# Graph block: GCN aggregation, linear attention with MLP, top-1 mixture of experts

A Trainium2 kernel in Tile, and a series of changes to it. Each change is traced through the code, then its result is given.

The kernel sorts 200,000 edges by destination block into tiles of 128 slots on VectorE, scatters them to `elist` by indirect DMA, and counts degrees with one-hot matmuls into `deg_ps`. Loop `pa` normalizes the nodes, forms the linear-attention sums and writes scaled node features to both `acc` and `g_dram`; loop `pb` finishes attention and its MLP in `qx`. The aggregation loop gathers 128 rows of `g_dram` per edge tile, multiplies them by a one-hot `oh` on TensorE into a PSUM tile `ps`, and adds `ps` into the block of `acc` that `bkt` names. Loop `pc` and the routing code then choose one expert per node under a capacity, and the expert and output loops run through `xbuf` and `ybuf` in DRAM. Slots come from tile pools with tracked accesses, and `tc.manual_schedule` fixes the DVE order in the aggregation loop only.

## The inputs

The reference program's inputs, by name, type and shape:

~~~text
x: float32 [6250, 256]
src: int32 [200000]
dst: int32 [200000]
L0_gnn_W: float32 [256, 256]
L0_gnn_b: float32 [256]
L0_mix_Wqkv: float32 [768, 256]
L0_mix_ln1_g: float32 [256]
L0_mix_ln1_b: float32 [256]
L0_mix_W1: float32 [256, 256]
L0_mix_b1: float32 [256]
L0_mix_W2: float32 [256, 256]
L0_mix_b2: float32 [256]
L0_mix_ln2_g: float32 [256]
L0_mix_ln2_b: float32 [256]
L0_ffn_gate_w: float32 [256, 8]
L0_ffn_gate_b: float32 [8]
L0_ffn_w1: float32 [8, 256, 1024]
L0_ffn_b1: float32 [8, 1024]
L0_ffn_w2: float32 [8, 1024, 256]
L0_ffn_b2: float32 [8, 256]
~~~

## The kernel

This version passes the check below.

~~~python
from contextlib import ExitStack
import concourse.bass as bass
import concourse.tile as tile
from concourse import mybir
from concourse._compat import with_exitstack
F32 = mybir.dt.float32
BF16 = mybir.dt.bfloat16
I32 = mybir.dt.int32
U16 = mybir.dt.uint16
AF = mybir.ActivationFunctionType
OP = mybir.AluOpType
AX = mybir.AxisListType
PSUM = bass.MemoryType.PSUM
DRAM = bass.MemoryType.DRAM
P = 128
N_NODES = 6250
N_EDGES = 200000
D = 256
NB = 49
TAIL = N_NODES - (NB - 1) * P
EP = 125
EC = N_EDGES // EP
ECH = 400
DCH = 64
NT = (N_EDGES + NB * (P - 1)) // P
N_EXP = 8
DFF = 1024
CAP = 977
SLOTS = N_EXP * CAP
NCT = (CAP + P - 1) // P
EPS = 1e-5
FAR = 1.0e6
@with_exitstack
def graph_block_kernel(
    ctx: ExitStack,
    tc: tile.TileContext,
    x, src, dst, gnn_w, gnn_b, wqkv_t, ln1_g, ln1_b, w1_t, b1_c, w2_t, b2, ln2_g, ln2_b,
    gate_w, gate_b, fw1, fb1_c, fw2, fb2, out,
):
    nc = tc.nc
    V = nc.vector
    groups = [(t, 4) for t in range(0, NB - 1, 4)] + [(NB - 1, 1)]
    def rows(t):
        return P if t < NB - 1 else TAIL
    def node_rows(ap, t0, n):
        r = rows(t0)
        return ap[t0 * P:t0 * P + n * r, :].rearrange("(t p) d -> p t d", p=r)
    const = ctx.enter_context(tc.tile_pool(name="const", bufs=1))
    keep = ctx.enter_context(tc.tile_pool(name="keep", bufs=1))
    dram = ctx.enter_context(tc.tile_pool(name="dram", bufs=1, space=DRAM))
    jp = const.tile([P, P], I32, name="jp")
    nc.gpsimd.iota(jp, pattern=[[1, P]], base=0, channel_multiplier=-1)
    rowf = const.tile([P, P], F32, name="rowf")
    nc.gpsimd.iota(rowf, pattern=[[1, P]], base=0, channel_multiplier=0,
                   allow_small_or_imprecise_dtypes=True)
    ident = const.tile([P, P], F32, name="ident")
    V.tensor_scalar(ident, jp, 0.0, None, op0=OP.is_equal)
    before = const.tile([P, P], F32, name="before")
    V.tensor_scalar(before, jp, 0.0, None, op0=OP.is_gt)
    upto = const.tile([P, P], F32, name="upto")
    V.tensor_scalar(upto, jp, 0.0, None, op0=OP.is_ge)
    ones = const.tile([P, P], F32, name="ones")
    V.memset(ones, 1.0)
    zeros = const.tile([P, D], F32, name="zeros")
    V.memset(zeros, 0.0)
    hv = const.tile([P, 4, 32], F32, name="hv")
    nc.gpsimd.iota(hv, pattern=[[-32, 4], [0, 32]], base=0, channel_multiplier=1,
                   allow_small_or_imprecise_dtypes=True)
    hmask = const.tile([P, 4, 32], F32, name="hmask")
    V.tensor_scalar(hmask, hv, 0.0, None, op0=OP.is_ge)
    V.scalar_tensor_tensor(hmask, hv, 31.0, hmask, op0=OP.is_le, op1=OP.mult)
    valid = const.tile([P, NB], F32, name="valid")
    nc.gpsimd.iota(valid, pattern=[[P, NB]], base=0, channel_multiplier=1,
                   allow_small_or_imprecise_dtypes=True)
    V.tensor_scalar(valid, valid, float(N_NODES) - 0.5, None, op0=OP.is_lt)
    iota8 = const.tile([P, N_EXP], F32, name="iota8")
    nc.gpsimd.iota(iota8, pattern=[[1, N_EXP]], base=0, channel_multiplier=0,
                   allow_small_or_imprecise_dtypes=True)
    iota8p = const.tile([P, N_EXP], F32, name="iota8p")
    V.tensor_scalar(iota8p, iota8, float(N_EXP), None, op0=OP.add)
    elist = dram.tile([P * NT, 2], I32, name="elist")
    g_dram = dram.tile([N_NODES + 1, D], F32, name="g_dram")
    xbuf = dram.tile([SLOTS, D], F32, name="xbuf")
    ybuf = dram.tile([SLOTS, D], F32, name="ybuf")
    acc = keep.tile([P, NB, D], F32, name="acc")
    mv = keep.tile([P, NB, 2], F32, name="mv")
    rstd = keep.tile([P, NB], F32, name="rstd")
    dinv = keep.tile([P, NB], F32, name="dinv")
    kvb = keep.tile([P, 2, 132], F32, name="kvb")
    lgt = keep.tile([P, NB, N_EXP], F32, name="lgt")
    coef = keep.tile([P, NB], F32, name="coef")
    put = keep.tile([P, NB], I32, name="put")
    get = keep.tile([P, NB], I32, name="get")
    def rsqrt(pool, o, v, shape, name):
        s = pool.tile(shape, F32, name=f"rs_s{name}", tag=f"rs_s{name}")
        nc.scalar.activation(s, v, AF.Sqrt)
        r = pool.tile(shape, F32, name=f"rs_r{name}", tag=f"rs_r{name}")
        V.reciprocal(r, s)
        V.tensor_mul(s, r, r)
        V.tensor_mul(s, s, v)
        V.tensor_scalar(s, s, -0.5, 1.5, op0=OP.mult, op1=OP.add)
        V.tensor_mul(o, r, s)
    def norm_stats(pool, s, r, n, name):
        m = pool.tile([P, 4, 2], F32, name=f"m{name}", tag=f"m{name}")
        for i in range(n):
            six = pool.tile([P, 6], F32, name=f"six{name}", tag=f"six{name}")
            V.bn_stats(six[:r], s[:r, i, :])
            V.bn_aggr(m[:r, i, :], six[:r])
        ve = pool.tile([P, 4], F32, name=f"ve{name}", tag=f"ve{name}")
        V.tensor_scalar(ve[:r, :n], m[:r, :n, 1], EPS, None, op0=OP.add)
        rs = pool.tile([P, 4], F32, name=f"rs{name}", tag=f"rs{name}")
        sq = pool.tile([P, 4], F32, name=f"sq{name}", tag=f"sq{name}")
        nc.scalar.activation(sq[:r, :n], ve[:r, :n], AF.Sqrt)
        V.reciprocal(rs[:r, :n], sq[:r, :n])
        V.tensor_mul(sq[:r, :n], rs[:r, :n], rs[:r, :n])
        V.tensor_mul(sq[:r, :n], sq[:r, :n], ve[:r, :n])
        V.tensor_scalar(sq[:r, :n], sq[:r, :n], -0.5, 1.5, op0=OP.mult, op1=OP.add)
        V.tensor_mul(rs[:r, :n], rs[:r, :n], sq[:r, :n])
        return m, rs
    wpool = ctx.enter_context(tc.tile_pool(name="wts", bufs=1))
    def load_w(ap, o, name):
        w = wpool.tile([P, 2, o], F32, name=name)
        nc.scalar.dma_start(w, ap.rearrange("(c p) o -> p c o", p=P))
        return w
    def spread(ap, pool, name, n=D):
        w = pool.tile([P, n], F32, name=name)
        nc.scalar.dma_start(w, bass.AP(tensor=ap.tensor, offset=ap.offset, ap=[[0, P], [1, n]]))
        return w
    wqkv_s = load_w(wqkv_t, 3 * D, "wqkv_s")
    gnn_w_s = load_w(gnn_w, D, "gnn_w_s")
    w1_s = load_w(w1_t, D, "w1_s")
    w2_s = load_w(w2_t, D, "w2_s")
    gate_s = load_w(gate_w, N_EXP, "gate_s")
    b1_s = wpool.tile([P, 2], F32, name="b1_s")
    nc.scalar.dma_start(b1_s, b1_c)
    gnn_b_s = spread(gnn_b, wpool, "gnn_b_s")
    ln1_g_s = spread(ln1_g, wpool, "ln1_g_s")
    ln1_b_s = spread(ln1_b, wpool, "ln1_b_s")
    ln2_g_s = spread(ln2_g, wpool, "ln2_g_s")
    ln2_b_s = spread(ln2_b, wpool, "ln2_b_s")
    b2_s = spread(b2, wpool, "b2_s")
    gate_b_s = spread(gate_b, wpool, "gate_b_s", N_EXP)
    qx_stack = ExitStack()
    qx = qx_stack.enter_context(tc.tile_pool(name="qx", bufs=1)).tile([P, NB, D], F32, name="qx")
    edges = ExitStack()
    epool = edges.enter_context(tc.tile_pool(name="edges", bufs=1))
    pay = epool.tile([EP, EC, 2], I32, name="pay")
    addr = epool.tile([EP, EC], I32, name="addr")
    bkt = epool.tile([1, NT], I32, name="bkt")
    with tc.tile_pool(name="rank", bufs=1) as rp, tc.tile_pool(name="rankps", bufs=1, space=PSUM) as rps:
        raw_stack = ExitStack()
        raw = raw_stack.enter_context(tc.tile_pool(name="raw", bufs=1))
        dt = raw.tile([EP, EC], I32, name="dt")
        nc.sync.dma_start(dt, dst.rearrange("(p c) -> p c", p=EP))
        st = raw.tile([EP, EC], I32, name="st")
        nc.scalar.dma_start(st, src.rearrange("(p c) -> p c", p=EP))
        for t0, n in groups:
            r = rows(t0)
            nc.sync.dma_start(qx[:r, t0:t0 + n, :], node_rows(x, t0, n))
        init = raw.tile([P, NT // 9, 2], I32, name="init")
        assert NT % 9 == 0
        V.memset(init[:, :, 0], N_NODES)
        V.memset(init[:, :, 1], -1)
        ev = elist.rearrange("(p c) x -> p c x", p=P)
        w9 = NT // 9
        for i in range(9):
            nc.scalar.dma_start(ev[:, i * w9:(i + 1) * w9, :], init)
        hi_i = raw.tile([EP, EC], I32, name="hi_i")
        V.tensor_scalar(hi_i, dt, 7, None, op0=OP.arith_shift_right)
        hi = rp.tile([EP, EC], BF16, name="hi")
        V.tensor_copy(hi, hi_i)
        junk = raw.tile([EP, EC], BF16, name="junk")
        tot = rp.tile([EP, NB], F32, name="tot")
        for b in range(NB):
            V.tensor_scalar(junk, hi, float(b), None, op0=OP.is_equal, op1=OP.add,
                            accum_out=tot[:, b:b + 1])
        cnt_ps = rps.tile([NB, 1], F32, name="cnt_ps")
        nc.tensor.matmul(cnt_ps, tot, ones[:EP, :1], start=True, stop=True)
        cnt = rp.tile([NB, 1], I32, name="cnt")
        V.tensor_scalar(cnt, cnt_ps, float(P - 1), None, op0=OP.add)
        nti = rp.tile([NB, 1], I32, name="nti")
        V.tensor_scalar(nti, cnt, 7, None, op0=OP.arith_shift_right)
        ntf = rp.tile([NB, 1], F32, name="ntf")
        V.tensor_copy(ntf, nti)
        ntb = rp.tile([NB, P], F32, name="ntb")
        V.tensor_scalar(ntb, ones[:NB, :], ntf, None, op0=OP.mult)
        b128 = rp.tile([NB, NB], F32, name="b128")
        V.tensor_scalar(b128, before[:NB, :NB], float(P), None, op0=OP.mult)
        base_ps = rps.tile([EP, NB], F32, name="base_ps")
        nc.tensor.matmul(base_ps, before[:EP, :EP], tot, start=True, stop=False)
        nc.tensor.matmul(base_ps, ntb[:, :EP], b128, start=False, stop=True)
        carry = rp.tile([EP, NB], F32, name="carry")
        V.tensor_scalar(carry, base_ps, -1.0, None, op0=OP.add)
        tb_ps = rps.tile([NB, 1], F32, name="tb_ps")
        nc.tensor.matmul(tb_ps, before[:NB, :NB], ntf, start=True, stop=True)
        tb = rp.tile([NB, 1], F32, name="tb")
        V.tensor_copy(tb, tb_ps)
        begun = raw.tile([NB, NT], F32, name="begun")
        nc.gpsimd.iota(begun, pattern=[[1, NT]], base=0, channel_multiplier=0,
                       allow_small_or_imprecise_dtypes=True)
        V.tensor_scalar(begun, begun, tb, None, op0=OP.is_ge)
        for c0 in range(0, NT, 512):
            w = min(512, NT - c0)
            bk_ps = rps.tile([1, 512], F32, name="bk_ps", tag="bk_ps", bufs=2)
            nc.tensor.matmul(bk_ps[:, :w], ones[:NB, :1], begun[:, c0:c0 + w], start=True, stop=True)
            V.tensor_scalar(bkt[:, c0:c0 + w], bk_ps[:, :w], -1.0, None, op0=OP.add)
        V.tensor_scalar(pay[:, :, 1], dt, P - 1, None, op0=OP.bitwise_and)
        V.tensor_copy(pay[:, :, 0], st)
        raw_stack.close()
        one_h = rp.tile([EP, ECH], BF16, name="one_h")
        V.memset(one_h, 1.0)
        rw_stack = ExitStack()
        rw = rw_stack.enter_context(tc.tile_pool(name="rankw", bufs=3))
        for k in range(EC // ECH):
            s = slice(k * ECH, (k + 1) * ECH)
            pos = rw.tile([EP, ECH], F32, name="pos", tag="pos", bufs=2)
            V.memset(pos, 0.0)
            for b in range(NB):
                m = rw.tile([EP, ECH], U16, name="m", tag="m")
                V.tensor_scalar(m, hi[:, s], float(b), None, op0=OP.is_equal)
                cum = rw.tile([EP, ECH], F32, name="cum", tag="cum")
                V.tensor_tensor_scan(cum, one_h, m, carry[:, b:b + 1], op0=OP.mult, op1=OP.add)
                V.copy_predicated(pos, m, cum)
                if (k + 1) * ECH < EC:
                    nc.scalar.copy(carry[:, b:b + 1], cum[:, ECH - 1:ECH])
            pi = rw.tile([EP, ECH], I32, name="pi", tag="pi", bufs=2)
            V.tensor_copy(pi, pos)
            lane = rw.tile([EP, ECH], I32, name="lane", tag="lane", bufs=2)
            V.tensor_scalar(lane, pi, P - 1, None, op0=OP.bitwise_and)
            V.tensor_scalar(pi, pi, 7, None, op0=OP.arith_shift_right)
            V.scalar_tensor_tensor(addr[:, s], lane, float(NT), pi, op0=OP.mult, op1=OP.add)
            for c in range(k * ECH, (k + 1) * ECH):
                ins = nc.gpsimd.indirect_dma_start(
                    out=elist, out_offset=bass.IndirectOffsetOnAxis(ap=addr[:, c:c + 1], axis=0),
                    in_=pay[:, c, :], in_offset=None)
                tc.declare_no_dep(ins.ins, group="slots", reason="each edge has a slot of its own")
                tc.add_to_no_dep_group("slots", ins.ins)
        rw_stack.close()
        dw_stack = ExitStack()
        dw = dw_stack.enter_context(tc.tile_pool(name="degw", bufs=2))
        lo = rp.tile([EP, EC], BF16, name="lo")
        V.tensor_copy(lo, pay[:, :, 1])
        deg_ps = rps.tile([P, NB], F32, name="deg_ps")
        for k in range(EC // DCH):
            s = slice(k * DCH, (k + 1) * DCH)
            oh_l = dw.tile([EP, P, DCH], BF16, name="oh_l", tag="oh_l")
            oh_h = dw.tile([EP, NB, DCH], BF16, name="oh_h", tag="oh_h")
            for v in range(P):
                V.tensor_scalar(oh_l[:, v, :], lo[:, s], float(v), None, op0=OP.is_equal)
            for b in range(NB):
                V.tensor_scalar(oh_h[:, b, :], hi[:, s], float(b), None, op0=OP.is_equal)
            for c in range(DCH):
                nc.tensor.matmul(deg_ps, oh_l[:, :, c], oh_h[:, :, c],
                                 start=(k == 0 and c == 0), stop=((k + 1) * DCH == EC and c == DCH - 1))
        deg = rp.tile([P, NB], F32, name="deg")
        V.tensor_scalar(deg, deg_ps, 1.0, None, op0=OP.add)
        rsqrt(rp, dinv, deg, [P, NB], "d")
        dw_stack.close()
        nc.scalar.dma_start(g_dram[N_NODES:N_NODES + 1, :], zeros[:1, :])
        for i in range(0, SLOTS, P):
            n = min(P, SLOTS - i)
            nc.scalar.dma_start(xbuf[i:i + n, :], zeros[:n, :])
    with tc.tile_pool(name="pa", bufs=2) as pa, tc.tile_pool(name="pa1", bufs=1) as pa1, \
            tc.tile_pool(name="paps", bufs=1, space=PSUM) as pps:
        V.memset(mv, 0.0)
        V.memset(acc[:, NB - 1, :], 0.0)
        for t in range(NB):
            r = rows(t)
            six = pa.tile([P, 6], F32, name="six", tag="six")
            V.bn_stats(six[:r], qx[:r, t, :])
            V.bn_aggr(mv[:r, t, :], six[:r])
        ve = pa1.tile([P, NB], F32, name="ve")
        V.tensor_scalar(ve, mv[:, :, 1], EPS, None, op0=OP.add)
        rsqrt(pa1, rstd, ve, [P, NB], "x")
        vas = []
        for i in range(3):
            va = pa1.tile([P, 2, 129], F32, name=f"va{i}")
            V.memset(va[:, :, 128:129], 1.0)
            vas.append(va)
        kv_ps = []
        for g in range(2):
            kp = pps.tile([P, 129], F32, name=f"kv_ps{g}")
            kv_ps.append(kp)
        for t0, n in groups:
            r = rows(t0)
            nn = n * r
            xn = pa.tile([P, 4, D], F32, name="xn", tag="xn")
            for i in range(n):
                V.tensor_scalar(xn[:r, i, :], qx[:r, t0 + i, :], mv[:r, t0 + i, 0:1],
                                rstd[:r, t0 + i:t0 + i + 1], op0=OP.subtract, op1=OP.mult)
            xnt = pa.tile([P, 2, 512], F32, name="xnt", tag="xnt")
            for c in range(2):
                tp = pps.tile([P, 512], F32, name="tp", tag="tp", bufs=2)
                for i in range(n):
                    nc.tensor.transpose(tp[:, i * P:i * P + r], xn[:r, i, c * P:(c + 1) * P],
                                        ident[:r, :r])
                nc.scalar.copy(xnt[:, c, :nn], tp[:, :nn])
            for g in range(2):
                qp = pps.tile([P, 512], F32, name="qp", tag="qp", bufs=2)
                for c in range(2):
                    nc.tensor.matmul(qp[:, :nn], wqkv_s[:, c, g * P:(g + 1) * P], xnt[:, c, :nn],
                                     start=(c == 0), stop=(c == 1))
                ex = pa.tile([P, 512], F32, name="ex", tag="ex")
                nc.scalar.activation(ex[:, :nn], qp[:, :nn], AF.Exp)
                re = pa.tile([P, 512], F32, name="re", tag="re")
                nc.scalar.activation(re[:, :nn], qp[:, :nn], AF.Relu)
                V.scalar_tensor_tensor(
                    qx[:, t0:t0 + n, g * P:g * P + r], ex[:, :nn].rearrange("p (t m) -> p t m", m=r), 1.0,
                    re[:, :nn].rearrange("p (t m) -> p t m", m=r), op0=OP.min, op1=OP.add)
            for i in range(n):
                t = t0 + i
                cols = slice(i * P, i * P + r)
                kp = pps.tile([P, 512], F32, name="kp", tag="kp")
                for c in range(2):
                    nc.tensor.matmul(kp[:r, :], xnt[:, c, cols], wqkv_s[:, c, D:3 * D],
                                     start=(c == 0), stop=(c == 1))
                hp = pps.tile([P, D], F32, name="hp", tag="hp")
                for c in range(2):
                    nc.tensor.matmul(hp[:r, :], xnt[:, c, cols], gnn_w_s[:, c, :],
                                     start=(c == 0), stop=(c == 1))
                ek = pa.tile([P, D], F32, name="ek", tag="ek")
                nc.scalar.activation(ek[:r], kp[:r, :D], AF.Exp)
                rk = pa.tile([P, D], F32, name="rk", tag="rk")
                nc.scalar.activation(rk[:r], kp[:r, :D], AF.Relu)
                va = vas[t % 3]
                nc.scalar.copy(va[:r, :, 0:128], kp[:r, D:].rearrange("p (g m) -> p g m", g=2))
                kt = pa.tile([P, D], F32, name="kt", tag="kt")
                V.scalar_tensor_tensor(kt[:r], ek[:r], 1.0, rk[:r], op0=OP.min, op1=OP.add)
                for g in range(2):
                    nc.tensor.matmul(kv_ps[g], kt[:r, g * P:(g + 1) * P], va[:r, g, :],
                                     start=(t == 0), stop=(t == NB - 1))
                V.tensor_scalar(acc[:r, t, :], hp[:r, :], dinv[:r, t:t + 1], None, op0=OP.mult)
            nc.sync.dma_start(node_rows(g_dram, t0, n), acc[:r, t0:t0 + n, :])
        for g in range(2):
            V.tensor_tensor(kvb[:, g, 0:128], kv_ps[g][:, 0:128], hmask.rearrange("p a b -> p (a b)"),
                            op=OP.mult)
            V.tensor_scalar(kvb[:, g, 128:132], hmask[:, :, 0], kv_ps[g][:, 128:129], None, op0=OP.mult)
    with tc.tile_pool(name="pb", bufs=2) as pb, tc.tile_pool(name="pbps", bufs=2, space=PSUM) as bps:
        for t0, n in groups:
            r = rows(t0)
            nn = n * r
            xt = pb.tile([P, 4, D], F32, name="xt", tag="xt")
            nc.sync.dma_start(xt[:r, :n, :], node_rows(x, t0, n))
            s = pb.tile([P, 4, D], F32, name="s", tag="s")
            for i in range(n):
                t = t0 + i
                ap_ = bps.tile([P, 2, 132], F32, name="ap_", tag="ap_")
                for g in range(2):
                    nc.tensor.matmul(ap_[:r, g, :], qx[:, t, g * P:g * P + r], kvb[:, g, :],
                                     start=True, stop=True)
                z = pb.tile([P, 2, 4], F32, name="z", tag="z")
                V.tensor_scalar(z[:r], ap_[:r, :, 128:132], 1e-6, None, op0=OP.add)
                V.reciprocal(z[:r], z[:r])
                for g in range(2):
                    V.tensor_tensor(
                        s[:r, i, g * P:(g + 1) * P].rearrange("p (h m) -> p h m", h=4),
                        ap_[:r, g, 0:128].rearrange("p (h m) -> p h m", h=4),
                        z[:r, g, :].unsqueeze(2).to_broadcast([r, 4, 32]), op=OP.mult)
                xn = pb.tile([P, D], F32, name="xnb", tag="xnb")
                V.tensor_scalar(xn[:r], xt[:r, i, :], mv[:r, t, 0:1], rstd[:r, t:t + 1],
                                op0=OP.subtract, op1=OP.mult)
                V.tensor_add(s[:r, i, :], s[:r, i, :], xn[:r])
            m1, r1 = norm_stats(pb, s, r, n, "1")
            x1 = pb.tile([P, 4, D], F32, name="x1", tag="x1")
            for i in range(n):
                V.tensor_scalar(x1[:r, i, :], s[:r, i, :], m1[:r, i, 0:1], r1[:r, i:i + 1],
                                op0=OP.subtract, op1=OP.mult)
            V.tensor_mul(x1[:r, :n, :], x1[:r, :n, :], ln1_g_s[:r].unsqueeze(1).to_broadcast([r, n, D]))
            V.tensor_add(x1[:r, :n, :], x1[:r, :n, :], ln1_b_s[:r].unsqueeze(1).to_broadcast([r, n, D]))
            x1t = pb.tile([P, 2, 512], F32, name="x1t", tag="x1t", bufs=1)
            for c in range(2):
                tp = bps.tile([P, 512], F32, name="tpb", tag="tpb")
                for i in range(n):
                    nc.tensor.transpose(tp[:, i * P:i * P + r], x1[:r, i, c * P:(c + 1) * P],
                                        ident[:r, :r])
                nc.scalar.copy(x1t[:, c, :nn], tp[:, :nn])
            ht = pb.tile([P, 2, 512], F32, name="ht", tag="ht", bufs=1)
            for g in range(2):
                hp = bps.tile([P, 512], F32, name="hpb", tag="hpb")
                for c in range(2):
                    nc.tensor.matmul(hp[:, :nn], w1_s[:, c, g * P:(g + 1) * P], x1t[:, c, :nn],
                                     start=(c == 0), stop=(c == 1))
                nc.scalar.activation(ht[:, g, :nn], hp[:, :nn], AF.Gelu, bias=b1_s[:, g:g + 1])
            s2 = pb.tile([P, 4, D], F32, name="s2", tag="s2")
            for i in range(n):
                yp = bps.tile([P, D], F32, name="yp", tag="yp")
                for g in range(2):
                    nc.tensor.matmul(yp[:r, :], ht[:, g, i * P:i * P + r], w2_s[:, g, :],
                                     start=(g == 0), stop=(g == 1))
                V.tensor_add(s2[:r, i, :], yp[:r, :], b2_s[:r])
            V.tensor_add(s2[:r, :n, :], s2[:r, :n, :], x1[:r, :n, :])
            m2, r2 = norm_stats(pb, s2, r, n, "2")
            for i in range(n):
                V.tensor_scalar(s2[:r, i, :], s2[:r, i, :], m2[:r, i, 0:1], r2[:r, i:i + 1],
                                op0=OP.subtract, op1=OP.mult)
            V.tensor_mul(s2[:r, :n, :], s2[:r, :n, :], ln2_g_s[:r].unsqueeze(1).to_broadcast([r, n, D]))
            V.tensor_add(s2[:r, :n, :], s2[:r, :n, :], ln2_b_s[:r].unsqueeze(1).to_broadcast([r, n, D]))
            V.tensor_add(qx[:r, t0:t0 + n, :], s2[:r, :n, :], xt[:r, :n, :])
    with tc.tile_pool(name="ga1", bufs=1) as ga1, tc.tile_pool(name="ga", bufs=8) as ga, \
            tc.tile_pool(name="gaps", bufs=8, space=PSUM) as gps:
        eb = ga1.tile([P, NT, 2], I32, name="eb")
        nc.sync.dma_start(eb, elist.rearrange("(p c) x -> p c x", p=P))
        idx = ga1.tile([P, NT], I32, name="idx")
        V.tensor_copy(idx, eb[:, :, 0])
        lof = ga1.tile([P, NT], F32, name="lof")
        V.tensor_copy(lof, eb[:, :, 1])
        ahead, hot = 4, {}
        with tc.manual_schedule(engines={mybir.EngineType.DVE}):
            for j in range(NT + ahead):
                if j < NT:
                    gt = ga.tile([P, D], F32, name="gt", tag="gt")
                    nc.gpsimd.indirect_dma_start(
                        out=gt, out_offset=None, in_=g_dram,
                        in_offset=bass.IndirectOffsetOnAxis(ap=idx[:, j:j + 1], axis=0))
                    oh = ga.tile([P, P], F32, name="oh", tag="oh")
                    V.tensor_scalar(oh, rowf, lof[:, j:j + 1], None, op0=OP.is_equal)
                    ps = gps.tile([P, D], F32, name="ps", tag="ps")
                    nc.tensor.matmul(ps, oh, gt, start=True, stop=True)
                    hot[j] = ps
                if j >= ahead:
                    i = j - ahead
                    b = V.value_load(bkt[0:1, i:i + 1], min_val=0, max_val=NB - 1)
                    dest = acc[:, bass.ds(b, 1), :].rearrange("p a d -> p (a d)")
                    V.tensor_add(dest, dest, hot.pop(i))
    edges.close()
    V.memset(lgt, 0.0)
    with tc.tile_pool(name="pc", bufs=2) as pc, tc.tile_pool(name="pcps", bufs=2, space=PSUM) as cps:
        for t0, n in groups:
            r = rows(t0)
            nn = n * r
            for i in range(n):
                V.scalar_tensor_tensor(acc[:r, t0 + i, :], acc[:r, t0 + i, :], dinv[:r, t0 + i:t0 + i + 1],
                                       gnn_b_s[:r], op0=OP.mult, op1=OP.add)
            V.scalar_tensor_tensor(acc[:r, t0:t0 + n, :], acc[:r, t0:t0 + n, :], 0.0,
                                   qx[:r, t0:t0 + n, :], op0=OP.max, op1=OP.add)
            m3, r3 = norm_stats(pc, acc[:, t0:t0 + n, :], r, n, "3")
            for i in range(n):
                V.tensor_scalar(qx[:r, t0 + i, :], acc[:r, t0 + i, :], m3[:r, i, 0:1], r3[:r, i:i + 1],
                                op0=OP.subtract, op1=OP.mult)
            xmt = pc.tile([P, 2, 512], F32, name="xmt", tag="xmt")
            for c in range(2):
                tp = cps.tile([P, 512], F32, name="tpc", tag="tpc")
                for i in range(n):
                    nc.tensor.transpose(tp[:, i * P:i * P + r], qx[:r, t0 + i, c * P:(c + 1) * P],
                                        ident[:r, :r])
                nc.scalar.copy(xmt[:, c, :nn], tp[:, :nn])
            for i in range(n):
                lp = cps.tile([P, N_EXP], F32, name="lp", tag="lp")
                for c in range(2):
                    nc.tensor.matmul(lp[:r, :], xmt[:, c, i * P:i * P + r], gate_s[:, c, :],
                                     start=(c == 0), stop=(c == 1))
                V.tensor_add(lgt[:r, t0 + i, :], lp[:r, :], gate_b_s[:r])
    with tc.tile_pool(name="rt", bufs=1) as rt, tc.tile_pool(name="rtps", bufs=1, space=PSUM) as tps:
        full = [P, NB, N_EXP]
        def per_token(ap):
            return ap.unsqueeze(2).to_broadcast(full)
        red = rt.tile([P, NB], F32, name="red")
        V.tensor_reduce(red, lgt, AX.X, OP.max)
        pr = rt.tile(full, F32, name="pr")
        V.tensor_tensor(pr, lgt, per_token(red), op=OP.subtract)
        nc.scalar.activation(pr, pr, AF.Exp)
        V.tensor_reduce(red, pr, AX.X, OP.add)
        V.reciprocal(red, red)
        V.tensor_tensor(pr, pr, per_token(red), op=OP.mult)
        top = rt.tile([P, NB], F32, name="top")
        V.tensor_reduce(top, pr, AX.X, OP.max)
        cand = rt.tile(full, F32, name="cand")
        V.tensor_tensor(cand, pr, per_token(top), op=OP.is_equal)
        V.scalar_tensor_tensor(cand, cand, -float(N_EXP), iota8p.unsqueeze(1).to_broadcast(full),
                               op0=OP.mult, op1=OP.add)
        ei = rt.tile([P, NB], F32, name="ei")
        V.tensor_reduce(ei, cand, AX.X, OP.min)
        oh = rt.tile(full, F32, name="ohr")
        V.tensor_tensor(oh, iota8.unsqueeze(1).to_broadcast(full), per_token(ei), op=OP.is_equal)
        V.tensor_tensor(oh, oh, per_token(valid), op=OP.mult)
        ohf = oh.rearrange("p t e -> p (t e)")
        in_ps = tps.tile([P, NB * N_EXP], F32, name="in_ps")
        nc.tensor.matmul(in_ps, upto, ohf, start=True, stop=True)
        to_ps = tps.tile([P, NB * N_EXP], F32, name="to_ps")
        nc.tensor.matmul(to_ps, ones, ohf, start=True, stop=True)
        tt = rt.tile(full, F32, name="tt")
        V.tensor_copy(tt.rearrange("p t e -> p (t e)"), to_ps)
        run = rt.tile(full, F32, name="run")
        for e in range(N_EXP):
            V.tensor_tensor_scan(run[:, :, e], ones[:, :NB], tt[:, :, e], 0.0, op0=OP.mult, op1=OP.add)
        V.tensor_sub(run, run, tt)
        V.tensor_add(run.rearrange("p t e -> p (t e)"), run.rearrange("p t e -> p (t e)"), in_ps)
        V.tensor_mul(run, run, oh)
        pos = rt.tile([P, NB], F32, name="posr")
        V.tensor_reduce(pos, run, AX.X, OP.add)
        kept = rt.tile([P, NB], F32, name="kept")
        V.tensor_scalar(kept, pos, float(CAP), None, op0=OP.is_le)
        V.tensor_mul(coef, top, kept)
        first = rt.tile([P, NB], F32, name="first")
        V.tensor_scalar(first, ei, float(CAP), -1.0, op0=OP.mult, op1=OP.add)
        a = rt.tile([P, NB], F32, name="a")
        V.scalar_tensor_tensor(a, pos, float(CAP), first, op0=OP.min, op1=OP.add)
        V.tensor_copy(get, a)
        V.tensor_scalar(kept, kept, -FAR, FAR, op0=OP.mult, op1=OP.add)
        V.tensor_add(a, a, kept)
        V.tensor_copy(put, a)
    for t in range(NB):
        r = rows(t)
        ins = nc.gpsimd.indirect_dma_start(
            out=xbuf, out_offset=bass.IndirectOffsetOnAxis(ap=put[:r, t:t + 1], axis=0),
            in_=qx[:r, t, :], in_offset=None, bounds_check=SLOTS - 1, oob_is_err=False)
        tc.declare_no_dep(ins.ins, group="tokens", reason="each token has a slot of its own")
        tc.add_to_no_dep_group("tokens", ins.ins)
    qx_stack.close()
    with tc.tile_pool(name="fw", bufs=2) as fw, tc.tile_pool(name="fc", bufs=1) as fc, \
            tc.tile_pool(name="fps", bufs=2, space=PSUM) as fps:
        fb1_s = fc.tile([P, N_EXP * 8], F32, name="fb1_s")
        nc.scalar.dma_start(fb1_s, fb1_c)
        fb2_s = fc.tile([P, N_EXP, D], F32, name="fb2_s")
        nc.scalar.dma_start(fb2_s.rearrange("p e d -> p (e d)"),
                            bass.AP(tensor=fb2.tensor, offset=fb2.offset, ap=[[0, P], [1, N_EXP * D]]))
        last = CAP - (NCT - 1) * P
        for e in range(N_EXP):
            w1e = fw.tile([P, 2, DFF], F32, name="w1e", tag="w1e")
            nc.sync.dma_start(w1e, fw1[e].rearrange("(c p) f -> p c f", p=P))
            w2e = fw.tile([P, DFF // P, D], F32, name="w2e", tag="w2e")
            nc.sync.dma_start(w2e, fw2[e].rearrange("(c p) d -> p c d", p=P))
            xe = fw.tile([P, NCT, D], F32, name="xe", tag="xe")
            r0 = e * CAP
            nc.sync.dma_start(xe[:, :NCT - 1, :],
                              xbuf[r0:r0 + (NCT - 1) * P, :].rearrange("(t p) d -> p t d", p=P))
            nc.sync.dma_start(xe[:last, NCT - 1, :], xbuf[r0 + (NCT - 1) * P:r0 + CAP, :])
            for i0 in range(0, NCT, 4):
                tiles = [(i, P if i < NCT - 1 else last) for i in range(i0, i0 + 4)]
                nn = sum(r for _, r in tiles)
                xet = fw.tile([P, 2, 512], F32, name="xet", tag="xet")
                for c in range(2):
                    tp = fps.tile([P, 512], F32, name="tpf", tag="tpf")
                    for i, r in tiles:
                        nc.tensor.transpose(tp[:, (i - i0) * P:(i - i0) * P + r],
                                            xe[:r, i, c * P:(c + 1) * P], ident[:r, :r])
                    V.tensor_copy(xet[:, c, :nn], tp[:, :nn])
                hm = fw.tile([P, DFF // P, 512], F32, name="hm", tag="hm")
                for f in range(DFF // P):
                    hp = fps.tile([P, 512], F32, name="hpf", tag="hpf", bufs=3)
                    for c in range(2):
                        nc.tensor.matmul(hp[:, :nn], w1e[:, c, f * P:(f + 1) * P], xet[:, c, :nn],
                                         start=(c == 0), stop=(c == 1))
                    nc.scalar.activation(hm[:, f, :nn], hp[:, :nn], AF.Relu,
                                         bias=fb1_s[:, e * 8 + f:e * 8 + f + 1])
                ye = fw.tile([P, 4, D], F32, name="ye", tag="ye")
                for i, r in tiles:
                    yp = fps.tile([P, D], F32, name="ypf", tag="ypf")
                    for f in range(DFF // P):
                        nc.tensor.matmul(yp[:r, :], hm[:, f, (i - i0) * P:(i - i0) * P + r], w2e[:, f, :],
                                         start=(f == 0), stop=(f == DFF // P - 1))
                    V.tensor_add(ye[:r, i - i0, :], yp[:r, :], fb2_s[:r, e, :])
                whole = [i for i, r in tiles if r == P]
                y0 = r0 + i0 * P
                nc.sync.dma_start(ybuf[y0:y0 + len(whole) * P, :].rearrange("(t p) d -> p t d", p=P),
                                  ye[:, :len(whole), :])
                if len(whole) < 4:
                    nc.sync.dma_start(ybuf[y0 + len(whole) * P:r0 + CAP, :], ye[:last, len(whole), :])
    with tc.tile_pool(name="fo", bufs=2) as fo:
        for t0, n in groups:
            r = rows(t0)
            y = fo.tile([P, 4, D], F32, name="y", tag="y")
            for i in range(n):
                yt = fo.tile([P, D], F32, name="yt", tag="yt", bufs=8)
                nc.gpsimd.indirect_dma_start(
                    out=yt[:r], out_offset=None, in_=ybuf,
                    in_offset=bass.IndirectOffsetOnAxis(ap=get[:r, t0 + i:t0 + i + 1], axis=0))
                V.tensor_scalar(y[:r, i, :], yt[:r], coef[:r, t0 + i:t0 + i + 1], None, op0=OP.mult)
            yv = y[:r, :n, :]
            fin = fo.tile([P, 4, D], I32, name="fin", tag="fin")
            V.tensor_scalar(fin[:r, :n, :], yv, 0.0, 0.0, op0=OP.mult, op1=OP.is_equal)
            rep = fo.tile([P, 4, D], F32, name="rep", tag="rep")
            V.tensor_scalar(rep[:r, :n, :], yv, 0.0, 1.0e4, op0=OP.is_gt, op1=OP.mult)
            neg = fo.tile([P, 4, D], F32, name="neg", tag="neg")
            V.tensor_scalar(neg[:r, :n, :], yv, 0.0, -1.0e4, op0=OP.is_lt, op1=OP.mult)
            V.tensor_add(rep[:r, :n, :], rep[:r, :n, :], neg[:r, :n, :])
            V.copy_predicated(rep[:r, :n, :], fin[:r, :n, :], yv)
            V.tensor_add(rep[:r, :n, :], rep[:r, :n, :], acc[:r, t0:t0 + n, :])
            nc.sync.dma_start(node_rows(out, t0, n), rep[:r, :n, :])
_INS = ["x", "src", "dst", "gnn_w", "gnn_b", "wqkv_t", "ln1_g", "ln1_b", "w1_t", "b1_c", "w2_t", "b2",
        "ln2_g", "ln2_b", "gate_w", "gate_b", "fw1", "fb1_c", "fw2", "fb2"]
def kernel(**inputs):
    import numpy as _np
    import concourse.bacc as _bacc
    import concourse.tile as _tile
    from concourse.bass_utils import run_bass_kernel_spmd as _run
    def given(name):
        return _np.asarray(inputs[name])
    arrays = {
        "x": given("x"), "src": given("src"), "dst": given("dst"),
        "gnn_w": given("L0_gnn_W"), "gnn_b": given("L0_gnn_b"),
        "wqkv_t": given("L0_mix_Wqkv").T,
        "ln1_g": given("L0_mix_ln1_g"), "ln1_b": given("L0_mix_ln1_b"),
        "w1_t": given("L0_mix_W1").T, "b1_c": given("L0_mix_b1").reshape(2, 128).T,
        "w2_t": given("L0_mix_W2").T, "b2": given("L0_mix_b2"),
        "ln2_g": given("L0_mix_ln2_g"), "ln2_b": given("L0_mix_ln2_b"),
        "gate_w": given("L0_ffn_gate_w"), "gate_b": given("L0_ffn_gate_b"),
        "fw1": given("L0_ffn_w1"), "fb1_c": given("L0_ffn_b1").reshape(64, 128).T,
        "fw2": given("L0_ffn_w2"), "fb2": given("L0_ffn_b2"),
    }
    nc = _bacc.Bacc("TRN2", target_bir_lowering=False, num_devices=1)
    sent, args = {}, []
    for name in _INS:
        a = _np.ascontiguousarray(arrays[name])
        sent[f"in_{name}"] = a
        args.append(nc.dram_tensor(f"in_{name}", a.shape, mybir.dt.from_np(a.dtype), kind="ExternalInput").ap())
    args.append(nc.dram_tensor("out_0", (N_NODES, D), F32, kind="ExternalOutput").ap())
    with _tile.TileContext(nc) as tc:
        graph_block_kernel(tc, *args)
    r = _run(nc, [sent], core_ids=[0])
    return r.results[0]["out_0"]
~~~

## The check

Each version is built for the chip and then run in the instruction-level simulator with its race detector on. The run must end, and the outputs must be finite and agree with the reference within bounds. A version can fail by a data race (a PSUM bank conflict among them), a semaphore race, a deadlock, NaN or inf, wrong values, a read of memory that it has not written, or a refusal by the build. The simulator fills memory that was never written with NaN and refuses most reads of bytes that still belong to an earlier tile. Tile gives a tile its slot at its first write; tiles of one tag take their slots in the order in which the code first writes them, while other ready work may be reordered; a deadlock over slots is found when the kernel is built.

## Change 1, to the kernel above

~~~diff
--- before.py
+++ after.py
@@ -397,7 +397,7 @@
             V.tensor_add(s2[:r, :n, :], s2[:r, :n, :], ln2_b_s[:r].unsqueeze(1).to_broadcast([r, n, D]))
             V.tensor_add(qx[:r, t0:t0 + n, :], s2[:r, :n, :], xt[:r, :n, :])
     with tc.tile_pool(name="ga1", bufs=1) as ga1, tc.tile_pool(name="ga", bufs=8) as ga, \
-            tc.tile_pool(name="gaps", bufs=8, space=PSUM) as gps:
+            tc.tile_pool(name="gaps", bufs=4, space=PSUM) as gps:
         eb = ga1.tile([P, NT, 2], I32, name="eb")
         nc.sync.dma_start(eb, elist.rearrange("(p c) x -> p c x", p=P))
         idx = ga1.tile([P, NT], I32, name="idx")
~~~

The change halves the `gaps` PSUM pool from eight buffers to four, while the aggregation loop still adds each `ps` four iterations after its matmul. Two things are to be checked: whether the add that frees a `ps` slot can always run without waiting on the matmul that takes that slot next, and whether every `ps` is read by its `V.tensor_add` before a later matmul overwrites its bank.

In iteration `j` the fixed DVE order is the `oh` write of tile `j`, the `V.value_load`, then the `V.tensor_add` of `ps` number `j - 4`. With four slots, matmul `j` takes the slot of `ps` number `j - 4` and so waits for that add. The add needs matmul `j - 4`, and the `oh` write ahead of it needs one of eight `oh` slots, freed by matmul `j - 8`. That matmul's own slot came from add `j - 12`, which DVE ran eight iterations earlier. No step of this chain needs matmul `j`. The schedule pins only DVE, so matmul `j` runs after the add although the code writes it before.

`hot` holds up to five handles just before `hot.pop(i)`, but a slot is given at the first write, so at most four own a bank. Each `ps` is 256 × 4 = 1,024 bytes per partition, padded to a 2 KiB bank of its own. Its release depends on both accessors, the matmul and the one add, so the next `start=True` matmul follows the read. Trips 1,611 to 1,614 only add, and all 1,611 tiles are consumed.

Verdict: it passes the check.

Result: the version passed the check.

## Change 2, to the kernel above

~~~diff
--- before.py
+++ after.py
@@ -21,7 +21,7 @@
 EP = 125
 EC = N_EDGES // EP
 ECH = 400
-DCH = 64
+DCH = 80
 NT = (N_EDGES + NB * (P - 1)) // P
 N_EXP = 8
 DFF = 1024
~~~

The change raises `DCH` from 64 to 80, so the degree count takes its one-hot tiles in wider and fewer chunks. Two things are to be checked: whether the chunks cover all `EC` columns with one `start` and one `stop` on `deg_ps`, and whether the double-buffered `oh_l` and `oh_h` fit in SBUF beside all pools open at that point.

`EC` is 200000 // 125 = 1600, and 1600 // 80 is 20 with no remainder. The slices `s` run from columns 0–79 to 1520–1599. `start` is true only at `k == 0 and c == 0`, and `(k + 1) * DCH == EC` holds only at `k` = 19, so `stop` is set once, at `c` = 79. All 1,600 matmuls form one group on `deg_ps`, and the count is complete.

Pool `degw` has `bufs=2`. One `oh_l` takes 128 × 80 × 2 = 20,480 bytes per partition and one `oh_h` takes 49 × 80 × 2 = 7,840, so the pool needs 56,640 bytes. `raw` and `rankw` are closed by then. Still open, with tiles padded to 32 bytes, are `const` 5,408, `keep` 54,336, `wts` 18,560, `qx` 50,176, `edges` 25,664 and `rank` 9,184, together 163,328.

The Trainium skill's SBUF page gives about 208 KiB usable per partition, or 212,992 bytes. At most 49,664 remain, at least 6,976 too few, so `degw` cannot be placed.

Verdict: the build refuses it.

Result: the version was refused by the build.

~~~text
ValueError: Not enough space for pool "degw" with 55.3125 kb per partition, max_allocated=0 in MemoryType.SB. There was 48.34375 kb per partition left
  Pool allocated at kernel.py:240
  line 609, in kernel: graph_block_kernel(tc, *args)
~~~

## Change 3, on top of change 1

~~~diff
--- before.py
+++ after.py
@@ -263,7 +263,6 @@
     with tc.tile_pool(name="pa", bufs=2) as pa, tc.tile_pool(name="pa1", bufs=1) as pa1, \
             tc.tile_pool(name="paps", bufs=1, space=PSUM) as pps:
         V.memset(mv, 0.0)
-        V.memset(acc[:, NB - 1, :], 0.0)
         for t in range(NB):
             r = rows(t)
             six = pa.tile([P, 6], F32, name="six", tag="six")
@@ -404,24 +403,19 @@
         V.tensor_copy(idx, eb[:, :, 0])
         lof = ga1.tile([P, NT], F32, name="lof")
         V.tensor_copy(lof, eb[:, :, 1])
-        ahead, hot = 4, {}
         with tc.manual_schedule(engines={mybir.EngineType.DVE}):
-            for j in range(NT + ahead):
-                if j < NT:
-                    gt = ga.tile([P, D], F32, name="gt", tag="gt")
-                    nc.gpsimd.indirect_dma_start(
-                        out=gt, out_offset=None, in_=g_dram,
-                        in_offset=bass.IndirectOffsetOnAxis(ap=idx[:, j:j + 1], axis=0))
-                    oh = ga.tile([P, P], F32, name="oh", tag="oh")
-                    V.tensor_scalar(oh, rowf, lof[:, j:j + 1], None, op0=OP.is_equal)
-                    ps = gps.tile([P, D], F32, name="ps", tag="ps")
-                    nc.tensor.matmul(ps, oh, gt, start=True, stop=True)
-                    hot[j] = ps
-                if j >= ahead:
-                    i = j - ahead
-                    b = V.value_load(bkt[0:1, i:i + 1], min_val=0, max_val=NB - 1)
-                    dest = acc[:, bass.ds(b, 1), :].rearrange("p a d -> p (a d)")
-                    V.tensor_add(dest, dest, hot.pop(i))
+            for j in range(NT):
+                gt = ga.tile([P, D], F32, name="gt", tag="gt")
+                nc.gpsimd.indirect_dma_start(
+                    out=gt, out_offset=None, in_=g_dram,
+                    in_offset=bass.IndirectOffsetOnAxis(ap=idx[:, j:j + 1], axis=0))
+                oh = ga.tile([P, P], F32, name="oh", tag="oh")
+                V.tensor_scalar(oh, rowf, lof[:, j:j + 1], None, op0=OP.is_equal)
+                ps = gps.tile([P, D], F32, name="ps", tag="ps")
+                nc.tensor.matmul(ps, oh, gt, start=True, stop=True)
+                b = V.value_load(bkt[0:1, j:j + 1], min_val=0, max_val=NB - 1)
+                dest = acc[:, bass.ds(b, 1), :].rearrange("p a d -> p (a d)")
+                V.tensor_add(dest, dest, ps)
     edges.close()
     V.memset(lgt, 0.0)
     with tc.tile_pool(name="pc", bufs=2) as pc, tc.tile_pool(name="pcps", bufs=2, space=PSUM) as cps:
~~~

The change drops the memset of the last block of `acc` and adds each `ps` in the iteration that computes it, instead of four iterations later. Two things are to be checked: whether every element of `acc` that the 128-partition `V.tensor_add` reads has been written before, and whether the fixed DVE order lets each `gt`, `oh` and `ps` slot be freed before its next use.

`TAIL` is 6250 − 48 × 128 = 106. The only write left to block 48 of `acc` before the aggregation is `V.tensor_scalar(acc[:r, t, :], ...)` with `r` = 106, so partitions 106–127 of that block hold nothing. `dest` is `acc[:, bass.ds(b, 1), :]`, all 128 partitions, and the add reads it. `bkt` counts the buckets whose first tile is at or before `j`, minus one. At most 1,611 tiles are used, and at most 1,610 if bucket 48 is empty, so bucket 48 begins by tile 1,610 and `b` reaches 48 for any input. The add of the first such tile reads 22 partitions of unwritten `acc`.

DVE runs `oh`, `V.value_load` and the add of tile `j` in turn. Matmul `j` waits for `ps` slot `j - 4` and the `oh` and `gt` slots of `j - 8`, all freed by earlier work, so no circle forms.

The simulator refuses the read. On a chip those rows would stay in their own lanes, and the lines after the loop read only the first `r` rows of each block of `acc`, so the output would be unharmed.

Verdict: it reads memory that it has not written, or goes out of bounds.

Result: the version read memory that it had not written, or went out of bounds.

~~~text
RuntimeError: Attempt to read data for sbuf tensor acc_93 (id: 18) accessed memory that's partially uninitialized
~~~

## Change 4, on top of change 1

~~~diff
--- before.py
+++ after.py
@@ -404,24 +404,19 @@
         V.tensor_copy(idx, eb[:, :, 0])
         lof = ga1.tile([P, NT], F32, name="lof")
         V.tensor_copy(lof, eb[:, :, 1])
-        ahead, hot = 4, {}
         with tc.manual_schedule(engines={mybir.EngineType.DVE}):
-            for j in range(NT + ahead):
-                if j < NT:
-                    gt = ga.tile([P, D], F32, name="gt", tag="gt")
-                    nc.gpsimd.indirect_dma_start(
-                        out=gt, out_offset=None, in_=g_dram,
-                        in_offset=bass.IndirectOffsetOnAxis(ap=idx[:, j:j + 1], axis=0))
-                    oh = ga.tile([P, P], F32, name="oh", tag="oh")
-                    V.tensor_scalar(oh, rowf, lof[:, j:j + 1], None, op0=OP.is_equal)
-                    ps = gps.tile([P, D], F32, name="ps", tag="ps")
-                    nc.tensor.matmul(ps, oh, gt, start=True, stop=True)
-                    hot[j] = ps
-                if j >= ahead:
-                    i = j - ahead
-                    b = V.value_load(bkt[0:1, i:i + 1], min_val=0, max_val=NB - 1)
-                    dest = acc[:, bass.ds(b, 1), :].rearrange("p a d -> p (a d)")
-                    V.tensor_add(dest, dest, hot.pop(i))
+            for j in range(NT):
+                gt = ga.tile([P, D], F32, name="gt", tag="gt")
+                nc.gpsimd.indirect_dma_start(
+                    out=gt, out_offset=None, in_=g_dram,
+                    in_offset=bass.IndirectOffsetOnAxis(ap=idx[:, j:j + 1], axis=0))
+                oh = ga.tile([P, P], F32, name="oh", tag="oh")
+                V.tensor_scalar(oh, rowf, lof[:, j:j + 1], None, op0=OP.is_equal)
+                ps = gps.tile([P, D], F32, name="ps", tag="ps")
+                nc.tensor.matmul(ps, oh, gt, start=True, stop=True)
+                b = V.value_load(bkt[0:1, j:j + 1], min_val=0, max_val=NB - 1)
+                dest = acc[:, bass.ds(b, 1), :].rearrange("p a d -> p (a d)")
+                V.tensor_add(dest, dest, ps)
     edges.close()
     V.memset(lgt, 0.0)
     with tc.tile_pool(name="pc", bufs=2) as pc, tc.tile_pool(name="pcps", bufs=2, space=PSUM) as cps:
~~~

The change removes the four-iteration lag from the aggregation loop, so each `ps` is added into `acc` in the iteration that computes it. Two things are to be checked: whether the fixed DVE order of `oh`, `value_load` and `V.tensor_add` leaves no circular wait with the matmuls over slots, and whether each add pairs its `ps` with the bucket that `bkt` holds for that same tile.

DVE now runs, per tile, the `oh` write, `V.value_load` and `V.tensor_add(dest, dest, ps)`. The add of tile `j` waits for matmul `j`. That matmul needs `oh` of tile `j`, already earlier on DVE; `gt` of tile `j`, gathered from the finished `idx` and `g_dram`; and the `ps` slot of tile `j - 4`, freed by an add four iterations earlier. The `oh` and `gt` slots, eight each, are freed by matmul `j - 8`, which add `j - 8` has already awaited. Every wait points to an earlier tile or an earlier line, so there is no circle.

`addr` is lane × `NT` + tile, and `eb` views `elist` as `"(p c) x -> p c x"`, so column `j` of `idx` and `lof` holds the 128 slots of tile `j`. `bkt` at `j` is the number of buckets begun by tile `j`, minus one, which is the bucket owning that tile. The load reads `bkt[0:1, j:j + 1]`, and its `b` indexes the `dest` that takes this `ps`. Unused slots gather the zero row and carry lane −1, so they add nothing.

Verdict: it passes the check.

Result: the version passed the check.

## Change 5, on top of change 4

~~~diff
--- before.py
+++ after.py
@@ -21,7 +21,7 @@
 EP = 125
 EC = N_EDGES // EP
 ECH = 400
-DCH = 64
+DCH = 80
 NT = (N_EDGES + NB * (P - 1)) // P
 N_EXP = 8
 DFF = 1024
@@ -404,19 +404,18 @@
         V.tensor_copy(idx, eb[:, :, 0])
         lof = ga1.tile([P, NT], F32, name="lof")
         V.tensor_copy(lof, eb[:, :, 1])
-        with tc.manual_schedule(engines={mybir.EngineType.DVE}):
-            for j in range(NT):
-                gt = ga.tile([P, D], F32, name="gt", tag="gt")
-                nc.gpsimd.indirect_dma_start(
-                    out=gt, out_offset=None, in_=g_dram,
-                    in_offset=bass.IndirectOffsetOnAxis(ap=idx[:, j:j + 1], axis=0))
-                oh = ga.tile([P, P], F32, name="oh", tag="oh")
-                V.tensor_scalar(oh, rowf, lof[:, j:j + 1], None, op0=OP.is_equal)
-                ps = gps.tile([P, D], F32, name="ps", tag="ps")
-                nc.tensor.matmul(ps, oh, gt, start=True, stop=True)
-                b = V.value_load(bkt[0:1, j:j + 1], min_val=0, max_val=NB - 1)
-                dest = acc[:, bass.ds(b, 1), :].rearrange("p a d -> p (a d)")
-                V.tensor_add(dest, dest, ps)
+        for j in range(NT):
+            gt = ga.tile([P, D], F32, name="gt", tag="gt")
+            nc.gpsimd.indirect_dma_start(
+                out=gt, out_offset=None, in_=g_dram,
+                in_offset=bass.IndirectOffsetOnAxis(ap=idx[:, j:j + 1], axis=0))
+            oh = ga.tile([P, P], F32, name="oh", tag="oh")
+            V.tensor_scalar(oh, rowf, lof[:, j:j + 1], None, op0=OP.is_equal)
+            ps = gps.tile([P, D], F32, name="ps", tag="ps")
+            nc.tensor.matmul(ps, oh, gt, start=True, stop=True)
+            b = V.value_load(bkt[0:1, j:j + 1], min_val=0, max_val=NB - 1)
+            dest = acc[:, bass.ds(b, 1), :].rearrange("p a d -> p (a d)")
+            V.tensor_add(dest, dest, ps)
     edges.close()
     V.memset(lgt, 0.0)
     with tc.tile_pool(name="pc", bufs=2) as pc, tc.tile_pool(name="pcps", bufs=2, space=PSUM) as cps:
~~~

The change raises `DCH` from 64 to 80 and takes the aggregation loop out of `tc.manual_schedule`, leaving its DVE order to the scheduler. Two things are to be checked: whether each `value_load` stays tied to its own `V.tensor_add` and the adds into `acc` stay ordered under reordering, and whether the larger `oh_l` and `oh_h` fit in SBUF beside the pools then open.

Each iteration takes `b` from `V.value_load(bkt[0:1, j:j + 1], ...)` and builds `dest` from `bass.ds(b, 1)`, so an add's address names its own load wherever DVE places the two. Each add also reads its own `ps` after matmul `j`, and both reads and writes the single tile `acc`, whose tracked accesses order one add behind another. Reordering leaves the pairing and the sums intact.

The memory question comes earlier in the code, inside the `rank` block. At `DCH` = 80 one `oh_l` is 128 × 80 × 2 = 20,480 bytes per partition and one `oh_h` is 49 × 80 × 2 = 7,840; `bufs=2` makes `degw` 56,640 bytes. Beneath it lie `const` 5,408, `keep` 54,336, `wts` 18,560, `qx` 50,176, `edges` 25,664 and `rank` 9,184, which is 163,328 bytes.

Of the roughly 208 KiB (212,992 bytes) that the Trainium skill's SBUF page calls usable, at most 49,664 are left. The pool lacks at least 6,976 bytes, so the build stops at `degw`, before the reordered loop matters.

Verdict: the build refuses it.

Result: the version was refused by the build.

~~~text
ValueError: Not enough space for pool "degw" with 55.3125 kb per partition, max_allocated=0 in MemoryType.SB. There was 48.34375 kb per partition left
  Pool allocated at kernel.py:240
  line 603, in kernel: graph_block_kernel(tc, *args)
~~~

## Change 6, on top of change 4

~~~diff
--- before.py
+++ after.py
@@ -397,7 +397,7 @@
             V.tensor_add(s2[:r, :n, :], s2[:r, :n, :], ln2_b_s[:r].unsqueeze(1).to_broadcast([r, n, D]))
             V.tensor_add(qx[:r, t0:t0 + n, :], s2[:r, :n, :], xt[:r, :n, :])
     with tc.tile_pool(name="ga1", bufs=1) as ga1, tc.tile_pool(name="ga", bufs=8) as ga, \
-            tc.tile_pool(name="gaps", bufs=4, space=PSUM) as gps:
+            tc.tile_pool(name="gaps", bufs=8, space=PSUM) as gps:
         eb = ga1.tile([P, NT, 2], I32, name="eb")
         nc.sync.dma_start(eb, elist.rearrange("(p c) x -> p c x", p=P))
         idx = ga1.tile([P, NT], I32, name="idx")
~~~

The change raises the `gaps` PSUM pool from four buffers to eight for the loop that adds each `ps` right after its matmul. Two things are to be checked: whether eight `ps` slots fit in PSUM together with any other PSUM pool open at that point, and whether the banks they take over from `pbps`, and later yield to `pcps`, change hands only after their last accesses.

A `ps` tile is 256 × 4 = 1,024 bytes per partition and is padded to one 2 KiB bank, so eight slots take eight banks. The Trainium skill's PSUM page gives exactly eight per partition. `rankps`, `paps` and `pbps` belong to `with` blocks that have ended, and `pcps` opens only after this one ends. `gaps` is the only PSUM pool open here, and it fits exactly.

`pbps` used two slots each of `ap_`, `tpb`, `hpb` and `yp`, also eight banks. A tile is released only after all its accessors, for instance `V.tensor_add(s2[:r, i, :], yp[:r, :], b2_s[:r])`, so the first eight matmuls follow the last reads. Loop `pb` reads nothing that the aggregation writes, so no wait runs back. From tile 8 on, matmul `j` waits for add `j - 8`, which stands earlier in the DVE order.

`pcps` is first written by transposes of `qx` rows computed from `acc`. Those follow the adds into `acc`, and each add is the only reader of its `ps`, so the banks are idle when they pass on.

Verdict: it passes the check.

Result: the version passed the check.
